# A change to a kernel

A Trainium2 kernel in raw Bass. Each change is traced through the code before it is run; then its result is given, and at the end why.

## The kernel

This version passes the check below. Parts that the changes do not touch are left out, as marked.

~~~python
from contextlib import ExitStack, nullcontext
import numpy as np
import concourse.bass as bass
from concourse import mybir
ALU = mybir.AluOpType
ACT = mybir.ActivationFunctionType
AX = mybir.AxisListType
F32 = mybir.dt.float32
F32R = mybir.dt.float32r
BF16 = mybir.dt.bfloat16
I32 = mybir.dt.int32
U32 = mybir.dt.uint32
P = 128
class Step:
    def __init__(self, m, off, every, count, stop=0):
        self.m, self.off, self.every, self.count, self.stop = m, off, every, count, stop
    def __add__(self, k):
        return Step(self.m, self.off + k, self.every, self.count, self.stop)
    def __sub__(self, k):
        return self + -k
    @property
    def fixed(self):
        return self.m is None
    @property
    def number(self):
        return self.off if self.fixed else self.m * self.every + self.off
    @property
    def exists(self):
        return not self.fixed or 0 <= self.off < self.count
    @property
    def largest(self):
        return self.off if self.fixed else (self.stop - 1) * self.every + self.off
    @property
    def slot(self):
        return self.off % self.every
    def turn(self, n=1, more=0):
        if self.fixed:
            return self.off // self.every * n + more
        return self.m * n + (self.off // self.every * n + more)
    def upto(self, each, n=None):
        n = each if n is None else n
        if self.fixed:
            return self.off * each + n
        return self.m * (self.every * each) + (self.off * each + n)
def build(nc, x, decay, first, mix_k, mix_v, mix_r, wkT, wvT, wrT, woT, w1, b1, w2, b2, wgT, bg, out):
    B, T, C = x.shape
    E, _, F = w1.shape
    CC = C // P
    TC = 256
    NCH = T // TC
    TH = TC // P
    J = B * TH
    N = B * TC
    W = CC * N
# ... lines 55 to 62 stand in the diff
    RECS = 3
    NOWHERE = 1 << 20
    FC = F // P
    PIECES = T // P
    RING = 4
    W1E, W2E = CC * F, FC * C
# ... lines 69 to 72 left out
    xs = nc.dram_tensor("records_dram", (DUMMY + BLK, REC), F32, kind="Internal").ap()
    ys = nc.dram_tensor("expert_out_dram", (2 * TOKENS, C), F32, kind="Internal").ap()
    x1d = nc.dram_tensor("x1_dram", (B, T, C), F32, kind="Internal").ap()
    with ExitStack() as ctx:
        def sb(name, shape, dt=F32, where=ctx):
            return where.enter_context(nc.sbuf_tensor(name, shape, dt))
        def sem(name):
            return ctx.enter_context(nc.semaphore(name))
        ident = sb("ident", [P, P])
        before = sb("before", [P, P])
        ones = sb("ones", [P, P])
        before_h = sb("before_h", [P, P], BF16)
        ones_h = sb("ones_h", [P, P], BF16)
# ... lines 86 to 89 left out
        b1_c = sb("b1_c", [P, E * FC])
        unmix_c = sb("unmix_c", [P, 3, CC])
        bg_b = sb("bg_b", [P, E])
        expert_no = sb("expert_no", [P, E])
# ... lines 94 to 99 stand in the diff
        score = sb("score", [P, NCH * J, 2])
        score_t = sb("score_t", [P, NCH * J, 2])
        pad_rec = sb("pad_rec", [P, REC])
        cnt_f = sb("cnt_f", [P, E])
        cnt_i = sb("cnt_i", [P, E], I32)
        blocks_i = sb("blocks_i", [P, E], I32)
        blocks_f = sb("blocks_f", [P, E])
        ends_f = sb("ends_f", [P, E])
        starts_f = sb("starts_f", [P, E])
        rowbase = sb("rowbase", [P, E])
# ... lines 110 to 121 left out
        ex_t = sb("ex_t", [P, BLOCKS], I32)
        par_t = sb("par_t", [P, BLOCKS], I32)
        rest_f = sb("rest_f", [P, BLOCKS])
        restbase = sb("restbase", [P, E])
        full_t = sb("full_t", [P, BLOCKS], I32)
# ... lines 127 to 132 left out
        phase_a = ExitStack()
        sb("w_slot0_place", [P, 2 * WE], F32, phase_a)
# ... lines 135 to 166 stand in the diff
        hot = sb("hot", [P, J, 2, E], F32, phase_a)
        seen = sb("seen", [P, E], BF16, phase_a)
        newly = sb("newly", [P, E], F32, phase_a)
        picks = sb("picks", [P, J, E], BF16, phase_a)
        rank = sb("rank", [P, J, E], F32, phase_a)
# ... lines 172 to 177 stand in the diff
        k_ps = ps("k_ps", [P, CC, N], phase_a)
        vr_ps = [ps(f"vr_ps{n}", [P, N], phase_a) for n in range(2)]
        wo_ps = ps("wo_ps", [P, TH, C], phase_a)
        small_ps = ps("small_ps", [P, 512], phase_a)
# ... lines 182 to 187 stand in the diff
        phase_b = ExitStack()
        b2_b = sb("b2_b", [P, E * C], F32, phase_b)
        recs = [sb(f"recs{n}", [P, BH, REC], F32, phase_b) for n in range(RING)]
        dest = [sb(f"dest{n}", [P, BH], I32, phase_b) for n in range(RING)]
        xTh = [sb(f"xTh{n}", [P, CC, BLK], F32R, phase_b) for n in range(2)]
        xTl = [sb(f"xTl{n}", [P, CC, BLK], F32R, phase_b) for n in range(2)]
# ... lines 194 to 202 stand in the diff
        res = [sb(f"res{n}", [P, B, C]) for n in range(RING)]
        y2 = [sb(f"y2_{n}", [P, B, C]) for n in range(RING)]
# ... lines 205 to 214 left out
        made, made2, padded = sem("made"), sem("made2"), sem("padded")
# ... lines 216 to 221 left out
        k_done, r_done, v_done, v_out, gate_out = sem("k_done"), sem("r_done"), sem("v_done"), sem("v_out"), sem("gate_out")
        o_carry, o_done, nd_done, nd_opening = (sem(n) for n in ("o_carry", "o_done", "nd_done", "nd_opening"))
# ... lines 224 to 227 left out
        wo_done, res_done, bn_done, mv_done = sem("wo_done"), sem("res_done"), sem("bn_done"), sem("mv_done")
        vare_done, rstd_done, x1_done = sem("vare_done"), sem("rstd_done"), sem("x1_done")
        label_done, cnt_done = sem("label_done"), sem("cnt_done")
        x1T_done, x1T_out, lg_done = sem("x1T_done"), sem("x1T_out"), sem("lg_done")
        route, rank_done, slots = sem("route"), sem("rank_done"), sem("slots")
# ... lines 233 to 238 stand in the diff
        bias1_in, bias1_turned = sem("bias1_in"), sem("bias1_turned")
        rec_in = [sem(f"rec_in{n}") for n in range(RING)]
        y_out = [sem(f"y_out{n}") for n in range(RING)]
        tx_done, txh_done, txl_done = sem("tx_done"), sem("txh_done"), sem("txl_done")
        mm1_done, act_done = sem("mm1_done"), sem("act_done")
        aTh_done, aTl_done = sem("aTh_done"), sem("aTl_done")
        mm2_done, y_done = [sem(f"mm2_done{n}") for n in range(BH)], sem("y_done")
        exp_done, score_done = sem("exp_done"), sem("score_done")
# ... lines 247 to 250 left out
        REC_DMAS = 2 * J * 16
        ROUTE1, ROUTE2 = 2 * J + 3, 7
        def chunks(body):
# ... lines 254 to 271 stand in the diff
            return eng.If(used > u.number) if u.largest >= ALWAYS else nullcontext()
        def pieces(eng, body):
            for n in range(RING):
                body(Step(None, n, RING, PIECES))
# ... lines 276 to 281 left out
        def after(eng, semaphore, value):
            if not isinstance(value, int) or value > 0:
                eng.wait_ge(semaphore, value)
# ... lines 285 to 298 left out
        def phase_b_may_start(eng):
            eng.wait_ge(table_done, 1)
            for n in range(2):
                eng.wait_ge(dummy_out[n], 2 * 16)
            for n in range(RECS):
                eng.wait_ge(rec_out[n], users(n) * REC_DMAS)
                eng.wait_ge(x1_out[n], users(n) * B * 16)
# ... lines 306 to 316 left out
        def _(sp):
# ... lines 318 to 329 left out
            sp.dma_start(b1_rows[:], b1.rearrange("e (c p) -> (e c) p", p=P)).then_inc(bias1_in, 16)
# ... lines 331 to 333 left out
            def load_raw(e):
                sp.dma_start(raw[:, 0:W1E].rearrange("p (c f) -> p c f", c=CC),
                             w1[e].rearrange("(c p) f -> p c f", p=P)).then_inc(raw_in, 16)
                sp.dma_start(raw[:, W1E:WE].rearrange("p (c d) -> p c d", c=FC),
                             w2[e].rearrange("(c p) d -> p c d", p=P)).then_inc(raw_in, 16)
            load_raw(0)
# ... lines 340 to 347 stand in the diff
                if (i - 2).exists:
                    sp.wait_ge(x1_done, (i - 2).upto(J))
                if i.exists:
                    load_chunk(sp, xres[i.slot], x, i, xres_in[i.slot])
                c = i - 2
# ... lines 353 to 368 stand in the diff
                if e == 2:
                    for b in range(B):
                        sp.dma_start(xx[:, :, b, :], x1d[b].rearrange("(q p) c -> p q c", p=P)).then_inc(xx_in, 16)
            used = blocks_in_use(sp)
            for n in range(RING):
                sp.wait_ge(y_out[n], -((n - ALWAYS) // RING) * 16 * BH)
            for n in range(ALWAYS, BLOCKS):
                with sp.If(used > n):
                    sp.wait_ge(y_out[n % RING], (n // RING + 1) * 16 * BH)
# ... lines 378 to 401 left out
        def _(pool):
# ... lines 403 to 407 left out
            pool.wait_ge(made, 2)
            pool.affine_select(out=ident[:], in_=ident[:], compare_op=ALU.not_equal, fill=1.0, base=0,
                               pattern=[[-1, P]], channel_multiplier=1).then_inc(made2, 1)
            pool.affine_select(out=before[:], in_=before[:], compare_op=ALU.is_gt, fill=0.0, base=0,
                               pattern=[[1, P]], channel_multiplier=-1).then_inc(made2, 1)
            pool.memset(ones_h[:], 1.0).then_inc(made2, 1)
            pool.iota(expert_no[:], [[1, E]], base=0, channel_multiplier=0,
                      allow_small_or_imprecise_dtypes=True).then_inc(made2, 1)
            pool.iota(region_no[:], [[REGION, E]], base=0, channel_multiplier=0,
# ... lines 417 to 422 stand in the diff
            pool.memset(pad_rec[:, C:C + 1], float(NOWHERE)).then_inc(padded, 1)
            pool.memset(pad_rec[:, C + 1:REC], -1.0).then_inc(padded, 1)
            def split(e):
                pool.wait_ge(raw_in, 32 * (e + 1))
                pool.tensor_scalar(wx[:, e % 2, 0, :], raw[:], 1.0, 0.0, ALU.mult, ALU.add).then_inc(hi_done, 1)
                pool.wait_ge(hi_done, e)
                pool.tensor_tensor(wx[:, e % 2, 1, :], raw[:], wx[:, e % 2, 0, :].bitcast(F32),
                                   ALU.subtract).then_inc(weights_ready, 1)
# ... lines 431 to 435 left out
            pool.iota(block_f[:], [[1, BLOCKS], [0, E]], base=0, channel_multiplier=0,
                      allow_small_or_imprecise_dtypes=True).then_inc(made, 1)
            pool.iota(block_row[:], [[BLK, BLOCKS]], base=-DUMMY, channel_multiplier=0,
                      allow_small_or_imprecise_dtypes=True).then_inc(made, 1)
# ... lines 440 to 443 left out
            def split_piece(i):
                at = bass.ds(i.number * PIECE, PIECE)
                last = i.fixed and i.number == NCH - 1
# ... lines 447 to 451 left out
            def spread_of(c):
# ... lines 453 to 458 left out
                pool.tensor_tensor(shift[:, c.slot, :], neg_mean[:], rstd[:, c.slot, :], ALU.mult).then_inc(rstd_done, 1)
            def send_records(c):
                at = c.number % RECS
                scattered(pool, c)
                pool.iota(rec[at][:, :, C:C + 1].rearrange("p (b h) a -> p b h a", b=B), [[2 * T, B], [2 * P, TH], [1, 1]],
                          base=2 * TC * c.number, channel_multiplier=2,
                          allow_small_or_imprecise_dtypes=True).then_inc(label_done, 1)
# ... lines 466 to 471 stand in the diff
                        n = 2 * j + k
                        pool.indirect_dma_start(
                            xs, bass.IndirectOffsetOnAxis(ap=slot_i[at][:, n:n + 1], axis=0),
                            rec[at][:, j, :], None, bounds_check=DUMMY - 1,
                            oob_is_err=False).then_inc(rec_out[at], 16)
# ... lines 477 to 521 left out
        def _(pe):
# ... lines 523 to 553 left out
            def score_rows(c):
                if c.exists:
# ... lines 556 to 560 left out
                    for j in range(J):
                        for cc in range(CC):
                            ins = pe.matmul(lg_ps[:, j, :], x1T[:, cc, j * P:(j + 1) * P], wg[:, cc, :],
# ... lines 564 to 590 left out
            def project_out(c, n):
# ... lines 592 to 595 left out
                else:
                    pe.wait_ge(res_done, c.upto(2, 1))
                pe.wait_ge(mixed_done, c.upto(B, n + 1))
                out_project(c, n)
            def transpose_x1(c):
                pe.wait_ge(x1_done, c.upto(J))
                for cc in range(CC):
                    for j in range(J):
# ... lines 604 to 613 stand in the diff
                              start=False, stop=False)
                pe.matmul(rank_ps, ones_h[:], seen[:].unsqueeze(1).broadcast_to([P, J, E]), start=False, stop=True).then_inc(rank_done, 1)
            def step(i):
# ... lines 617 to 624 left out
                else:
# ... lines 626 to 628 left out
                    if i.number == NCH:
                        transpose_x1(routed)
                        project_out(behind, 0)
                        score_rows(routed)
                        project_out(behind, 1)
# ... lines 634 to 641 stand in the diff
                            project_out(behind, 1)
                        score_rows(routed)
# ... lines 644 to 647 left out
                    if routed.exists:
                        rank_picks(routed)
                        if routed.number == NCH - 1:
# ... lines 651 to 657 stand in the diff
                    for f in range(2):
                        terms = [(cc, part, a) for cc in range(CC) for part, a in ((0, xTh), (0, xTl), (1, xTh))]
                        for k, (cc, part, xpart) in enumerate(terms):
                            off = cc * F + (2 * b + f) * P
                            ins = pe.matmul(hT_ps[b][:, f, :], wx[:, s, part, off:off + P], xpart[t.slot % 2][:, cc, :],
                                            start=k == 0, stop=k == len(terms) - 1)
                    ins.then_inc(mm1_done, 1)
            def product2(t, s, h):
                terms = [(fc, a, b) for fc in range(FC) for a, b in ((aTh, 0), (aTh, 1), (aTl, 0))]
                for k, (fc, apart, part) in enumerate(terms):
                    off = W1E + fc * C
# ... lines 669 to 696 stand in the diff
                        pe.wait_ge(aTl_done, t.upto(FC // 2))
                        after(pe, y_done, (t - 1).upto(BH))
                        with pe.If(slot == 0):
# ... lines 700 to 719 stand in the diff
            act.wait_ge(setup_dve, 1)
            act.activation(decay_c, decay_c, ACT.Exp).then_inc(setup_act, 1)
            def upper_weights(n):
                act.wait_ge(scaled[n], 2 * CC)
                act.activation(wq[:, n, :, 0, :, :], wscaled_of(n), ACT.Copy).then_inc(w_hi, 1)
            upper_weights(0)
            def copy_v(c, cc):
                act.wait_ge(v_done, c.upto(CC, cc + 1))
# ... lines 728 to 777 left out
            def step(i):
# ... lines 779 to 801 left out
                    normalise_x1(i - 1)
                if (i + 1).exists and i.number >= 0:
# ... lines 804 to 817 stand in the diff
                        act.wait_ge(mm1_done, u.upto(FC // 2, b + 1))
                        for f in range(2):
                            act.activation(hT_ps[b][:, f, :], hT_ps[b][:, f, :], func,
                                           bias=b1_c[:, bass.ds(expert * FC + (2 * b + f), 1)]).then_inc(act_done, 1)
                    if b > 0:
                        act.wait_ge(act_done, u.upto(FC, 2 * b))
# ... lines 824 to 829 stand in the diff
                if u.exists:
                    with if_used(act, used, u):
                        after(act, txl_done, (u - RING).upto(1))
                        load_records(u)
# ... lines 834 to 844 stand in the diff
                after(act, c_sum2, (i - RING).upto(1))
                flat = score[:].rearrange("p n k -> p (n k)")
                for b in range(B):
                    act.activation(y2[i.slot][:, b, :], yy[i.slot][:, b, C:2 * C], ACT.Copy,
                                   scale=flat[:, bass.ds(column(i, b, 1), 1)]).then_inc(y2_done, 1)
# ... lines 850 to 864 left out
        def _(dve):
# ... lines 866 to 875 left out
            def finish_setup():
# ... lines 877 to 879 left out
                dve.tensor_scalar(decay_c, decay_c, -1.0, None, ALU.mult).then_inc(setup_dve, 1)
                dve.wait_ge(setup_dve, 3)
                dve.tensor_tensor(first_c, first_c, decay_c, ALU.add).then_inc(setup_dve, 1)
                dve.memset(A2[:, :, :, 0:1], 0.0).then_inc(setup_dve, 1)
                for cc in range(CC):
                    dve.tensor_copy(w_row[:, cc, :], decay_c[:, cc:cc + 1].broadcast_to([P, TC])).then_inc(setup_dve, 1)
                dve.memset(seen[:], 0.0).then_inc(setup_dve, 1)
                dve.wait_ge(setup_dve, 6 + CC)
# ... lines 888 to 893 stand in the diff
                else:
                    dve.wait_ge(o_done, (i - 1).upto(CC * B))
                    dve.tensor_copy(o_all[:, :, :, 0:1], o_all[:, :, :, TC:TC + 1]).then_inc(o_carry, 1)
# ... lines 897 to 972 left out
            def numerator(i):
# ... lines 974 to 983 left out
                dve.wait_ge(gate_out, i.upto(CC))
                dve.tensor_tensor(num[:], num[:], gate[i.slot][:], ALU.mult).then_inc(gated_done, 1)
            def statistics(c):
                dve.wait_ge(res_done, c.upto(2))
# ... lines 988 to 991 left out
                for j in range(J):
# ... lines 993 to 998 stand in the diff
                dve.tensor_tensor(spread[:], hot[:], rank[:].unsqueeze(2).broadcast_to([P, J, 2, E]), ALU.mult).then_inc(slots, 1)
                dve.wait_ge(slots, c.upto(ROUTE2, 3))
                dve.tensor_tensor(seen[:], seen[:], newly[:], ALU.add).then_inc(slots, 1)
                dve.wait_ge(slots, c.upto(ROUTE2, 4))
                dve.tensor_reduce(slot_f[:], spread[:], AX.X, ALU.add).then_inc(slots, 1)
                dve.wait_ge(slots, c.upto(ROUTE2, 5))
                scattered(dve, c)
                dve.tensor_copy(slot_i[c.number % RECS][:].rearrange("p (j k) -> p j k", j=J), slot_f[:]).then_inc(slots, 1)
                dve.tensor_copy(rec[c.number % RECS][:, :, C + 1:REC], slot_f[:, :, 1:2]).then_inc(slots, 1)
# ... lines 1008 to 1016 left out
            def step(i):
# ... lines 1018 to 1024 left out
                elif i.number < NCH:
                    stages = [(stabilise, i), (divide, i - 1), (place, i - 3), (accumulate, i), (residual_0, i - 1), (numerator, i),
                              (residual_1, i - 1), (statistics, i - 1), (choose, i - 2), (lower_halves, i + 2)]
                    if i.number == NCH - 1:
                        stages += [(place, i - 2)]
                elif i.number == NCH:
# ... lines 1031 to 1036 stand in the diff
                        stage(c)
            chunks(step)
            step_no = [0]
            def link(ins):
# ... lines 1041 to 1060 stand in the diff
            link(dve.tensor_tensor(past_s[:], past_s[:], past_e[:], ALU.subtract))
            link(dve.tensor_reduce(ex_f[:], past_e[:], AX.X, ALU.add))
            link(dve.tensor_tensor(past_e[:], past_s[:], over(restbase), ALU.mult))
            link(dve.tensor_tensor(past_s[:], past_s[:], over(rowbase), ALU.mult))
            link(dve.tensor_reduce(row_f[:], past_s[:], AX.X, ALU.add))
            link(dve.tensor_reduce(rest_f[:], past_e[:], AX.X, ALU.add))
            link(dve.tensor_tensor(rest_f[:], rest_f[:], block_row[:], ALU.subtract))
            link(dve.tensor_scalar(full_t[:], rest_f[:], float(P + DUMMY), None, ALU.is_gt))
            link(dve.tensor_scalar(real_f[:], ex_f[:], float(E), None, ALU.is_lt))
            link(dve.tensor_tensor(real_f[:], real_f[:], block_row[:], ALU.mult))
            link(dve.scalar_tensor_tensor(out=row_f[:], in0=row_f[:], scalar=float(DUMMY), in1=real_f[:],
                                          op0=ALU.add, op1=ALU.add))
            link(dve.tensor_copy(row_t[:], row_f[:]))
            link(dve.tensor_tensor(own_f[:], row_f[:].unsqueeze(2).broadcast_to([P, BLOCKS, BH]),
# ... lines 1075 to 1126 stand in the diff
            def first_sum(i):
                dve.wait_ge(yy_in[i.slot], i.turn(16, 16))
                after(dve, c_res, (i - RING).upto(B))
                for b in range(B):
                    dve.scalar_tensor_tensor(
                        out=zz[i.slot][:, b, :], in0=yy[i.slot][:, b, 0:C], scalar=flat[:, bass.ds(column(i, b, 0), 1)],
                        in1=xx[:, bass.ds(i.number, 1), b, :].rearrange("p a c -> p (a c)"),
                        op0=ALU.mult, op1=ALU.add).then_inc(c_sum, 1)
# ... lines 1135 to 1155 left out
            last = Step(None, PIECES - 1, RING, PIECES)
# ... lines 1157 to 1176 left out
~~~

## The check

Each version is built for the chip and then run in the instruction-level simulator with its race detector on. The run must end, and the outputs must be finite and agree with the reference within bounds. A version can fail by a data race, a semaphore race, a deadlock, NaN or inf, wrong values, a read of memory that it has not written, or a refusal by the build. The simulator fills memory that was never written with NaN and refuses most reads of bytes that still belong to an earlier tile.

## Change 1, to the kernel above

~~~diff
--- before.py
+++ after.py
@@ -55,8 +55,10 @@
     TOKENS = B * T
     BLK = 256
     BH = BLK // P
-    BLOCKS = (2 * TOKENS + E * (BLK - 1)) // BLK
+    EARLY = 2
+    BLOCKS = EARLY + (2 * TOKENS + E * (BLK - 1)) // BLK
     ALWAYS = 2 * TOKENS // BLK
+    KNOWN = NCH - 3
     REGION = TOKENS + BLK
     DUMMY = E * REGION
     REC = C + 2
@@ -94,6 +96,11 @@
         region_no = sb("region_no", [P, E])
         lane = sb("lane", [P, BH])
         own_f = sb("own_f", [P, BLOCKS, BH])
+        own_early = sb("own_early", [P, EARLY, BH])
+        limit = sb("limit", [P, E])
+        done_f = sb("done_f", [P, E])
+        rest_no = sb("rest_no", [P, E])
+        left_f = sb("left_f", [P, E])
         half_neg = sb("half_neg", [P, J])
         eps_b = sb("eps_b", [P, J])
         top2 = sb("top2", [P, NCH, J, 2])
@@ -135,32 +142,16 @@
         rec = [sb(f"rec{n}", [P, J, REC], F32, phase_a) for n in range(RECS)]
         xin = [sb(f"xin{n}", [P, B, TH, C], F32, phase_a) for n in range(2)]
         xres = [sb(f"xres{n}", [P, B, TH, C], F32, phase_a) for n in range(2)]
-        xh = [sb(f"xh{n}", [P, CC, B, TC + 2], F32R, phase_a) for n in range(2)]
-        xl = [sb(f"xl{n}", [P, CC, B, TC + 2], F32R, phase_a) for n in range(2)]
-        wq = sb("wq", [P, 3, 2, 2, CC, C], F32R, phase_a)
         wo = sb("wo", [P, CC, C], F32, phase_a)
         wg = sb("wg", [P, CC, E], F32, phase_a)
-        w_row = sb("w_row", [P, CC, TC], F32, phase_a)
-        o_all = sb("o_all", [P, CC, B, TC + 1], F32, phase_a)
-        p_all = sb("p_all", [P, CC, B, TC + 1], F32, phase_a)
-        q_all = sb("q_all", [P, CC, B, TC + 1], F32, phase_a)
-        nd = sb("nd", [P, CC, B, TC], F32, phase_a)
-        bonus = sb("bonus", [P, CC, B, TC], F32, phase_a)
-        A2 = sb("A2", [P, CC, B, TC + 1], F32, phase_a)
-        B2 = sb("B2", [P, CC, B, TC + 1], F32, phase_a)
-        v = [sb(f"v{n}", [P, CC, B, TC], F32, phase_a) for n in range(2)]
-        gate = [sb(f"gate{n}", [P, CC, B, TC], F32, phase_a) for n in range(2)]
-        b2v = sb("b2v", [P, CC, B, TC + 1], F32, phase_a)
         num = sb("num", [P, CC, B, TC], F32, phase_a)
         den = sb("den", [P, CC, B, TC], F32, phase_a)
         r0 = sb("r0", [P, CC, B, TC], F32, phase_a)
         newton = sb("newton", [P, CC, B, TC], F32, phase_a)
-        mixed = newton
-        wraw = [nd, bonus, newton]
-        wscaled = [num, den, r0]
-        const_rows = sb("const_rows", [5 * CC, P], F32, phase_a)
-        b1_rows = sb("b1_rows", [E * FC, P], F32, phase_a)
         x1T = sb("x1T", [P, CC, N], F32, phase_a)
+        gate = [sb(f"gate{n}", [P, CC, B, TC], F32, phase_a) for n in range(2)]
+        b2v = sb("b2v", [P, CC, B, TC + 1], F32, phase_a)
+        v = [sb(f"v{n}", [P, CC, B, TC], F32, phase_a) for n in range(2)]
         m8 = sb("m8", [P, J, 8], F32, phase_a)
         i8 = sb("i8", [P, J, 8], U32, phase_a)
         idxf = sb("idxf", [P, J, 2], F32, phase_a)
@@ -172,6 +163,22 @@
         spread = sb("spread", [P, J, 2, E], F32, phase_a)
         slot_f = sb("slot_f", [P, J, 2], F32, phase_a)
         slot_i = [sb(f"slot_i{n}", [P, J * 2], I32, phase_a) for n in range(RECS)]
+        const_rows = sb("const_rows", [5 * CC, P], F32, phase_a)
+        b1_rows = sb("b1_rows", [E * FC, P], F32, phase_a)
+        xh = [sb(f"xh{n}", [P, CC, B, TC + 2], F32R, phase_a) for n in range(2)]
+        xl = [sb(f"xl{n}", [P, CC, B, TC + 2], F32R, phase_a) for n in range(2)]
+        wq = sb("wq", [P, 3, 2, 2, CC, C], F32R, phase_a)
+        w_row = sb("w_row", [P, CC, TC], F32, phase_a)
+        o_all = sb("o_all", [P, CC, B, TC + 1], F32, phase_a)
+        p_all = sb("p_all", [P, CC, B, TC + 1], F32, phase_a)
+        q_all = sb("q_all", [P, CC, B, TC + 1], F32, phase_a)
+        nd = sb("nd", [P, CC, B, TC], F32, phase_a)
+        bonus = sb("bonus", [P, CC, B, TC], F32, phase_a)
+        A2 = sb("A2", [P, CC, B, TC + 1], F32, phase_a)
+        B2 = sb("B2", [P, CC, B, TC + 1], F32, phase_a)
+        mixed = newton
+        wraw = [nd, bonus, newton]
+        wscaled = [num, den, r0]
         def ps(name, shape, where):
             return where.enter_context(nc.psum_tensor(name, shape, F32))
         xT_ps = ps("xT_ps", [P, CC, N], phase_a)
@@ -182,6 +189,7 @@
         lg_ps = small_ps[:, 0:J * E].rearrange("p (j e) -> p j e", j=J)
         rank_ps = small_ps[:, 64:64 + J * E].rearrange("p (j e) -> p j e", j=J)
         cnt_ps = small_ps[:, 128:128 + E]
+        early_ps = small_ps[:, 136:136 + E]
         phase_a.close()
         wx = sb("wx", [P, 2, 2, WE], F32R)
         xx = sb("xx", [P, PIECES, B, C])
@@ -194,9 +202,9 @@
         aTh = [sb(f"aTh{n}", [P, FC, BLK], F32R, phase_b) for n in range(2)]
         aTl = [sb(f"aTl{n}", [P, FC, BLK], F32R, phase_b) for n in range(2)]
         y_sb = [sb(f"y_sb{n}", [P, BH, C], F32, phase_b) for n in range(RING)]
+        y_ps = [ps(f"y_ps{n}", [P, 512], phase_b)[:, 0:C] for n in range(BH)]
         hT_ps = [ps(f"hT_ps{n}", [P, 2, BLK], phase_b) for n in range(FC // 2)]
         xT2_ps = ps("xT2_ps", [P, CC, BLK], phase_b)
-        y_ps = [ps(f"y_ps{n}", [P, 512], phase_b)[:, 0:C] for n in range(BH)]
         phase_b.close()
         yy = [sb(f"yy{n}", [P, B, 2 * C]) for n in range(RING)]
         zz = [sb(f"zz{n}", [P, B, C]) for n in range(RING)]
@@ -233,6 +241,7 @@
         rec_out = [sem(f"rec_out{n}") for n in range(RECS)]
         x1_out = [sem(f"x1_out{n}") for n in range(RECS)]
         dummy_out = [sem(f"dummy_out{n}") for n in range(2)]
+        known, dest_done, rows_clear = sem("known"), sem("dest_done"), sem("rows_clear")
         table, table_done, pads_out = sem("table"), sem("table_done"), sem("pads_out")
         bias_in, hi_done, weights_ready = sem("bias_in"), sem("hi_done"), sem("weights_ready")
         piece_hi, piece_lo = sem("piece_hi"), sem("piece_lo")
@@ -254,18 +263,20 @@
             for n in range(-2, NCH + 2):
                 body(Step(None, n, 2, NCH))
         def blocks_in_line(body):
-            for n in range(-2, BLOCKS + 1):
+            for n in range(EARLY, BLOCKS + 1):
                 body(Step(None, n, RING, BLOCKS))
         LAST = ALWAYS // RING * RING
         def blocks(eng, body):
             plain = lambda n: Step(None, n, RING, BLOCKS)
-            for n in range(-2, RING):
+            for n in range(EARLY, RING):
                 body(plain(n))
             with eng.Fori(1, LAST // RING) as m:
                 for n in range(RING):
                     body(Step(m, n, RING, BLOCKS, LAST // RING))
             for n in range(LAST, BLOCKS + 1):
                 body(plain(n))
+        def early_block(n):
+            return Step(None, n, RING, BLOCKS)
         def blocks_in_use(eng):
             return eng.value_load(ends[0:1, E - 1:E], min_val=ALWAYS, max_val=BLOCKS)
         def if_used(eng, used, u):
@@ -340,8 +351,19 @@
             sp.wait_ge(padded, 3)
             for n in range(2):
                 sp.dma_start(xs[DUMMY + 128 + 64 * n:DUMMY + 192 + 64 * n, :], pad_rec[64 * n:64 * n + 64, :]).then_inc(dummy_out[0], 16)
+            sp.dma_start(xs[0:EARLY * BLK, :].rearrange("(h p) c -> p h c", p=P),
+                         pad_rec[:].unsqueeze(1).broadcast_to([P, EARLY * BH, REC])).then_inc(rows_clear, 16)
+            def load_early():
+                for n in range(RECS):
+                    sp.wait_ge(rec_out[n], len(range(n, KNOWN, RECS)) * REC_DMAS)
+                sp.wait_ge(v_done, Step(None, NCH - 1, 2, NCH).upto(CC))
+                sp.wait_ge(r_done, Step(None, NCH - 1, 2, NCH).upto(CC))
+                for n in range(EARLY):
+                    sp.dma_start(recs[n][:], xs[n * BLK:(n + 1) * BLK, :].rearrange("(h p) c -> p h c", p=P)).then_inc(rec_in[n], 16)
             def step(i):
                 c = i + 2
+                if i.number == NCH:
+                    load_early()
                 if c.exists and (c - 2).exists:
                     sp.wait_ge(xT_done, (c - 2).upto(CC))
                     load_chunk(sp, xin[c.slot], x, c, xin_in[c.slot])
@@ -353,16 +375,15 @@
                 if c.exists:
                     store_chunk(sp, x1d, c, rec[c.number % RECS][:, :, 0:C].rearrange("p (b h) c -> p b h c", b=B), x1_out[c.number % RECS])
             chunks(step)
+            sp.dma_start(b2_b[:], b2.rearrange("(a e) c -> a (e c)", a=1).broadcast_to([P, E * C])).then_inc(bias_in, 16)
+            sp.wait_ge(weights_ready, 1)
+            load_raw(1)
             sp.wait_ge(table, 2)
             for e in range(E):
                 row = sp.value_load(pad_row[0:1, e:e + 1], min_val=0, max_val=DUMMY - BLK)
                 sp.dma_start(xs[bass.ds(row, BLK), :].rearrange("(h p) c -> p h c", p=P),
                              pad_rec[:].unsqueeze(1).broadcast_to([P, BH, REC])).then_inc(pads_out, 16)
             phase_b_may_start(sp)
-            sp.wait_ge(weights_ready, 1)
-            sp.wait_ge(rec_in[0], 16)
-            load_raw(1)
-            sp.dma_start(b2_b[:], b2.rearrange("(a e) c -> a (e c)", a=1).broadcast_to([P, E * C])).then_inc(bias_in, 16)
             for e in range(2, E):
                 sp.wait_ge(weights_ready, e)
                 load_raw(e)
@@ -417,6 +438,10 @@
                       allow_small_or_imprecise_dtypes=True).then_inc(made2, 1)
             pool.iota(lane[:], [[P, BH]], base=0, channel_multiplier=1,
                       allow_small_or_imprecise_dtypes=True).then_inc(made2, 1)
+            pool.iota(own_early[:], [[BLK, EARLY], [P, BH]], base=0, channel_multiplier=1,
+                      allow_small_or_imprecise_dtypes=True).then_inc(made, 1)
+            pool.memset(limit[:, 0:1], float(EARLY * BLK)).then_inc(made, 1)
+            pool.memset(limit[:, 1:E], 0.0).then_inc(made, 1)
             pool.memset(xh[0][:, :, :, 0:1].bitcast(F32), 0.0).then_inc(xh_done, 1)
             pool.memset(xl[0][:, :, :, 0:1].bitcast(F32), 0.0).then_inc(xl_done, 1)
             pool.memset(pad_rec[:, 0:C], 0.0).then_inc(padded, 1)
@@ -466,6 +491,11 @@
                 pool.wait_ge(label_done, c.upto(1))
                 pool.wait_ge(x1_done, c.upto(J))
                 pool.wait_ge(slots, c.upto(ROUTE2))
+                if c.number == 0:
+                    pool.wait_ge(rows_clear, 16)
+                if c.number == KNOWN:
+                    for n in range(EARLY):
+                        pool.wait_ge(rec_in[n], 16)
                 take_wait(pool)
                 for j in range(J):
                     for k in range(2):
@@ -604,10 +634,22 @@
                         ins = pe.transpose(xT_ps[:, cc, j * P:(j + 1) * P],
                                            rec[c.number % RECS][:, j, cc * P:(cc + 1) * P], ident[:])
                     ins.then_inc(x1T_done, 1)
+            def turn_early(n):
+                if n == 0:
+                    pe.wait_ge(res_done, Step(None, NCH - 1, 2, NCH).upto(2))
+                else:
+                    pe.wait_ge(txl_done, n)
+                pe.wait_ge(rec_in[n], 16)
+                for cc in range(CC):
+                    for h in range(BH):
+                        ins = pe.transpose(xT2_ps[:, cc, h * P:(h + 1) * P], recs[n][:, h, cc * P:(cc + 1) * P], ident[:])
+                ins.then_inc(tx_done, 1)
             def rank_picks(c):
                 if c.number == 0:
                     pe.wait_ge(halves_made, 1)
                 pe.wait_ge(route, c.upto(ROUTE1))
+                if c.number == KNOWN:
+                    pe.matmul(early_ps, ones_h[:], seen[:], start=True, stop=True).then_inc(known, 1)
                 pe.matmul(rank_ps, before_h[:], picks[:], start=True, stop=False)
                 for j in range(J - 1):
                     pe.matmul(rank_ps[:, j + 1:J, :], ones_h[:], picks[:, j:j + 1, :].broadcast_to([P, J - 1 - j, E]),
@@ -634,8 +676,12 @@
                     else:
                         if behind.exists:
                             project_out(behind, 0)
+                        if i.number > NCH:
+                            turn_early(0)
                         if routed.exists:
                             transpose_x1(routed)
+                        if i.number > NCH:
+                            turn_early(1)
                         if ahead.exists:
                             project_r(ahead)
                         if behind.exists:
@@ -651,7 +697,6 @@
                             pe.wait_ge(slots, routed.upto(ROUTE2, 4))
                             pe.matmul(cnt_ps, ones_h[:], seen[:], start=True, stop=True).then_inc(cnt_done, 1)
             chunks(step)
-            phase_b_may_start(pe)
             def product1(t, s):
                 for b in range(FC // 2):
                     after(pe, aTl_done, (t - 1).upto(FC // 2, b + 1))
@@ -669,28 +714,54 @@
                     ins = pe.matmul(y_ps[h], apart[t.slot % 2][:, fc, h * P:(h + 1) * P], wx[:, s, part, off:off + C],
                                     start=k == 0, stop=k == len(terms) - 1)
                 ins.then_inc(mm2_done[h], 1)
+            def turn_records(u):
+                pe.wait_ge(rec_in[u.slot], u.turn(16, 16))
+                after(pe, txl_done, (u - 1).upto(1))
+                for cc in range(CC):
+                    for h in range(BH):
+                        ins = pe.transpose(xT2_ps[:, cc, h * P:(h + 1) * P], recs[u.slot][:, h, cc * P:(cc + 1) * P], ident[:])
+                ins.then_inc(tx_done, 1)
+            def first_product(u):
+                expert = pe.value_load(ex_t[0:1, bass.ds(u.number, 1)], min_val=0, max_val=E - 1)
+                slot = expert % 2
+                pe.wait_ge(txl_done, u.upto(1))
+                pe.wait_ge(weights_ready, expert + 1)
+                with pe.If(slot == 0):
+                    product1(u, 0)
+                with pe.Else():
+                    product1(u, 1)
+            def early_products():
+                last = Step(None, NCH - 1, 2, NCH)
+                pe.wait_ge(nd_done, last.upto(CC))
+                pe.wait_ge(gate_out, last.upto(CC))
+                pe.wait_ge(v_out, last.upto(CC))
+                pe.wait_ge(weights_ready, 1)
+                pe.wait_ge(txl_done, 1)
+                product1(early_block(0), 0)
+                pe.wait_ge(txl_done, 2)
+                product1(early_block(1), 0)
+                pe.wait_ge(aTl_done, early_block(0).upto(FC // 2))
+                for h in range(BH):
+                    product2(early_block(0), 0, h)
+                phase_b_may_start(pe)
+                turn_records(early_block(2))
+                pe.wait_ge(aTl_done, early_block(1).upto(FC // 2))
+                pe.wait_ge(y_done, early_block(0).upto(BH))
+                for h in range(BH):
+                    product2(early_block(1), 0, h)
+                turn_records(early_block(3))
+                first_product(early_block(2))
+            early_products()
             used = blocks_in_use(pe)
             def block_step(t):
                 u = t + 2
                 if u.exists:
                     with if_used(pe, used, u):
-                        pe.wait_ge(rec_in[u.slot], u.turn(16, 16))
-                        after(pe, txl_done, (u - 1).upto(1))
-                        for cc in range(CC):
-                            for h in range(BH):
-                                ins = pe.transpose(xT2_ps[:, cc, h * P:(h + 1) * P], recs[u.slot][:, h, cc * P:(cc + 1) * P], ident[:])
-                        ins.then_inc(tx_done, 1)
+                        turn_records(u)
                 u = t + 1
                 if u.exists:
                     with if_used(pe, used, u):
-                        expert = pe.value_load(ex_t[0:1, bass.ds(u.number, 1)], min_val=0, max_val=E - 1)
-                        slot = expert % 2
-                        pe.wait_ge(txl_done, u.upto(1))
-                        pe.wait_ge(weights_ready, expert + 1)
-                        with pe.If(slot == 0):
-                            product1(u, 0)
-                        with pe.Else():
-                            product1(u, 1)
+                        first_product(u)
                 if t.exists:
                     with if_used(pe, used, t):
                         slot = pe.value_load(par_t[0:1, bass.ds(t.number, 1)], min_val=0, max_val=1)
@@ -700,20 +771,14 @@
                             product2(t, 0, 0)
                         with pe.Else():
                             product2(t, 1, 0)
-                        if t.fixed and t.number == 0:
+                        full = pe.value_load(full_t[0:1, bass.ds(t.number, 1)], min_val=0, max_val=1)
+                        with pe.If(full == 0):
+                            pe.sem_inc(mm2_done[1], 1)
+                        with pe.Else():
                             with pe.If(slot == 0):
                                 product2(t, 0, 1)
                             with pe.Else():
                                 product2(t, 1, 1)
-                        else:
-                            full = pe.value_load(full_t[0:1, bass.ds(t.number, 1)], min_val=0, max_val=1)
-                            with pe.If(full == 0):
-                                pe.sem_inc(mm2_done[1], 1)
-                            with pe.Else():
-                                with pe.If(slot == 0):
-                                    product2(t, 0, 1)
-                                with pe.Else():
-                                    product2(t, 1, 1)
             blocks_in_line(block_step)
         @block.scalar
         def _(act):
@@ -804,14 +869,11 @@
                     for cc in range(CC):
                         copy_v(i + 1, cc)
             chunks(step)
-            phase_b_may_start(act)
-            act.wait_ge(pads_out, 16 * E)
+            act.wait_ge(score_done, 1)
+            act.activation(score_t[:, :, 0:1], score_t[:, :, 0:1], ACT.Exp).then_inc(exp_done, 1)
             def load_records(u):
                 row = act.value_load(row_t[0:1, bass.ds(u.number, 1)], min_val=0, max_val=DUMMY)
                 act.dma_start(recs[u.slot][:], xs[bass.ds(row, BLK), :].rearrange("(h p) c -> p h c", p=P)).then_inc(rec_in[u.slot], 16)
-            load_records(Step(None, 0, RING, BLOCKS))
-            act.wait_ge(score_done, 1)
-            act.activation(score_t[:, :, 0:1], score_t[:, :, 0:1], ACT.Exp).then_inc(exp_done, 1)
             def activate(u, expert, func):
                 for b in range(FC // 2 + 1):
                     if b < FC // 2:
@@ -824,6 +886,21 @@
                         for h in range(BH):
                             after(act, mm2_done[h], (u - 2).upto(1))
                         act.activation(aTh[u.slot % 2][:, 2 * b - 2:2 * b, :], hT_ps[b - 1][:], ACT.Copy).then_inc(aTh_done, 1)
+            def activate_block(u):
+                expert = act.value_load(ex_t[0:1, bass.ds(u.number, 1)], min_val=0, max_val=E - 1)
+                with act.If(expert % 2 == 0):
+                    activate(u, expert, ACT.Gelu)
+                with act.Else():
+                    activate(u, expert, ACT.Silu)
+            activate(early_block(0), 0, ACT.Gelu)
+            activate(early_block(1), 0, ACT.Gelu)
+            phase_b_may_start(act)
+            act.wait_ge(pads_out, 16 * E)
+            load_records(early_block(2))
+            load_records(early_block(3))
+            act.wait_ge(txl_done, early_block(0).upto(1))
+            load_records(early_block(4))
+            activate_block(early_block(2))
             used = blocks_in_use(act)
             def block_step(t):
                 u = t + 3
@@ -834,11 +911,7 @@
                 u = t + 1
                 if u.exists:
                     with if_used(act, used, u):
-                        expert = act.value_load(ex_t[0:1, bass.ds(u.number, 1)], min_val=0, max_val=E - 1)
-                        with act.If(expert % 2 == 0):
-                            activate(u, expert, ACT.Gelu)
-                        with act.Else():
-                            activate(u, expert, ACT.Silu)
+                        activate_block(u)
             blocks(act, block_step)
             def second_outputs(i):
                 act.wait_ge(yy_in[i.slot], i.turn(16, 16))
@@ -888,6 +961,33 @@
                 dve.wait_ge(made2, 9)
                 dve.wait_ge(bias1_turned, 1)
                 dve.tensor_copy(b1_c[:], small_ps[:, 256:256 + E * FC]).then_inc(bias1_done, 1)
+            def halves(u, own):
+                dve.wait_ge(tx_done, u.upto(1))
+                after(dve, mm1_done, (u - 2).upto(FC // 2))
+                dve.tensor_copy(xTh[u.slot % 2][:], xT2_ps[:]).then_inc(txh_done, 1)
+                after(dve, y_out[u.slot], u.turn(16 * BH))
+                for h in range(BH):
+                    dve.scalar_tensor_tensor(
+                        out=dest[u.slot][:, h:h + 1], in0=recs[u.slot][:, h, C + 1:REC],
+                        scalar=own[:, :, h:h + 1].rearrange("p a b -> p (a b)"),
+                        in1=recs[u.slot][:, h, C:C + 1], op0=ALU.is_equal, op1=ALU.add).then_inc(dest_done, 1)
+                dve.wait_ge(txh_done, u.upto(1))
+                dve.tensor_tensor(xTl[u.slot % 2][:], xT2_ps[:], xTh[u.slot % 2][:].bitcast(F32),
+                                  ALU.subtract).then_inc(txl_done, 1)
+            def lower_parts(u):
+                for h in range(BH):
+                    after(dve, mm2_done[h], (u - 2).upto(1))
+                for b in range(FC // 2):
+                    dve.wait_ge(aTh_done, u.upto(FC // 2, b + 1))
+                    dve.tensor_tensor(aTl[u.slot % 2][:, 2 * b:2 * b + 2, :], hT_ps[b][:],
+                                      aTh[u.slot % 2][:, 2 * b:2 * b + 2, :].bitcast(F32),
+                                      ALU.subtract).then_inc(aTl_done, 1)
+            def outputs(u, expert):
+                after(dve, y_out[u.slot], u.turn(16 * BH))
+                for h in range(BH):
+                    dve.wait_ge(mm2_done[h], u.upto(1))
+                    dve.tensor_tensor(y_sb[u.slot][:, h, :], y_ps[h], b2_b[:, bass.ds(expert * C, C)],
+                                      ALU.add).then_inc(y_done, 1)
             def stabilise(i):
                 if i.fixed and i.number == 0:
                     dve.memset(o_all[:, :, :, 0:1], LOWEST).then_inc(o_carry, 1)
@@ -993,6 +1093,12 @@
                     dve.bn_aggr(mv[:, j, :], stats[:, j, :]).then_inc(mv_done, 1)
             def place(c):
                 dve.wait_ge(rank_done, c.upto(1))
+                if c.number == KNOWN:
+                    dve.wait_ge(made, 7)
+                    dve.wait_ge(known, 1)
+                    dve.tensor_tensor(done_f[:], early_ps, limit[:], ALU.min).then_inc(known, 1)
+                    dve.wait_ge(known, 2)
+                    dve.tensor_tensor(rest_no[:], region_no[:], done_f[:], ALU.add).then_inc(known, 1)
                 dve.tensor_tensor(rank[:], rank_ps, region_no[:].unsqueeze(1).broadcast_to([P, J, E]), ALU.add).then_inc(slots, 1)
                 dve.tensor_reduce(newly[:], picks[:].rearrange("p j e -> p e j"), AX.X, ALU.add).then_inc(slots, 1)
                 dve.wait_ge(slots, c.upto(ROUTE2, 2))
@@ -1031,6 +1137,8 @@
                     stages = [(divide, i - 1), (residual_0, i - 1), (choose, i - 2), (residual_1, i - 1), (statistics, i - 1),
                               (place, i - 2)]
                 else:
+                    for n in range(EARLY):
+                        halves(early_block(n), own_early[:, n:n + 1])
                     stages = [(choose, i - 2), (place, i - 2)]
                 for stage, c in stages:
                     if c.exists:
@@ -1041,20 +1149,29 @@
                 step_no[0] += 1
                 ins.then_inc(table, 1)
                 dve.wait_ge(table, step_no[0])
-            dve.wait_ge(made, 4)
+            dve.wait_ge(made, 7)
             dve.wait_ge(cnt_done, 1)
             link(dve.tensor_copy(cnt_f[:], cnt_ps))
             link(dve.tensor_tensor(pad_row[:], cnt_f[:], region_no[:], ALU.add))
-            link(dve.tensor_scalar(cnt_i[:], cnt_f[:], 1.0, float(BLK - 1), ALU.max, ALU.add))
+            dve.tensor_tensor(score_t[:, :, 0:1], top2[:].rearrange("p i j k -> p (i j) k")[:, :, 1:2],
+                              top2[:].rearrange("p i j k -> p (i j) k")[:, :, 0:1], ALU.subtract).then_inc(score_done, 1)
+            dve.wait_ge(known, 3)
+            link(dve.tensor_tensor(left_f[:], cnt_f[:], done_f[:], ALU.subtract))
+            link(dve.tensor_scalar(cnt_i[:], left_f[:], 1.0, float(BLK - 1), ALU.max, ALU.add))
             link(dve.tensor_scalar(blocks_i[:], cnt_i[:], BLK.bit_length() - 1, None, ALU.logical_shift_right))
             link(dve.tensor_copy(blocks_f[:], blocks_i[:]))
-            link(dve.tensor_tensor_scan(ends_f[:], ones[:, 0:E], blocks_f[:], 0.0, ALU.mult, ALU.add))
+            link(dve.tensor_tensor_scan(ends_f[:], ones[:, 0:E], blocks_f[:], float(EARLY), ALU.mult, ALU.add))
             link(dve.tensor_tensor(starts_f[:], ends_f[:], blocks_f[:], ALU.subtract))
             link(dve.tensor_copy(ends[:], ends_f[:]))
-            link(dve.scalar_tensor_tensor(out=rowbase[:], in0=starts_f[:], scalar=-float(BLK), in1=region_no[:],
+            link(dve.scalar_tensor_tensor(out=rowbase[:], in0=starts_f[:], scalar=-float(BLK), in1=rest_no[:],
                                           op0=ALU.mult, op1=ALU.add))
-            link(dve.scalar_tensor_tensor(out=restbase[:], in0=starts_f[:], scalar=float(BLK), in1=cnt_f[:],
+            link(dve.scalar_tensor_tensor(out=restbase[:], in0=starts_f[:], scalar=float(BLK), in1=left_f[:],
                                           op0=ALU.mult, op1=ALU.add))
+            dve.wait_ge(exp_done, 1)
+            link(dve.tensor_scalar(score[:, :, 1:2], score_t[:, :, 0:1], 1.0, None, ALU.add))
+            link(dve.reciprocal(score[:, :, 0:1], score[:, :, 1:2]))
+            link(dve.tensor_tensor(score[:, :, 1:2], score_t[:, :, 0:1], score[:, :, 0:1], ALU.mult))
+            lower_parts(early_block(0))
             over = lambda a: a[:].unsqueeze(1).broadcast_to([P, BLOCKS, E])
             link(dve.tensor_tensor(past_s[:], block_f[:], over(starts_f), ALU.is_ge))
             link(dve.tensor_tensor(past_e[:], block_f[:], over(ends_f), ALU.is_ge))
@@ -1075,52 +1192,29 @@
                                    lane[:].unsqueeze(1).broadcast_to([P, BLOCKS, BH]), ALU.add))
             link(dve.tensor_scalar(ex_t[:], ex_f[:], float(E - 1), None, ALU.min))
             link(dve.tensor_scalar(par_t[:], ex_t[:], 1, None, ALU.bitwise_and))
-            dve.tensor_tensor(score_t[:, :, 0:1], top2[:].rearrange("p i j k -> p (i j) k")[:, :, 1:2],
-                              top2[:].rearrange("p i j k -> p (i j) k")[:, :, 0:1], ALU.subtract).then_inc(score_done, 1)
             dve.tensor_copy(cnt_f[:], cnt_f[:]).then_inc(table_done, 1)
+            lower_parts(early_block(1))
+            dve.wait_ge(bias_in, 16)
+            outputs(early_block(0), 0)
             phase_b_may_start(dve)
+            halves(early_block(2), own_f[:, 2:3])
+            halves(early_block(3), own_f[:, 3:4])
+            lower_parts(early_block(2))
             used = blocks_in_use(dve)
             def block_step(t):
                 u = t - 1
                 if u.exists:
                     with if_used(dve, used, u):
                         expert = dve.value_load(ex_t[0:1, bass.ds(u.number, 1)], min_val=0, max_val=E - 1)
-                        if u.fixed and u.number == 0:
-                            dve.wait_ge(bias_in, 16)
-                        after(dve, y_out[u.slot], u.turn(16 * BH))
-                        for h in range(BH):
-                            dve.wait_ge(mm2_done[h], u.upto(1))
-                            dve.tensor_tensor(y_sb[u.slot][:, h, :], y_ps[h], b2_b[:, bass.ds(expert * C, C)],
-                                              ALU.add).then_inc(y_done, 1)
+                        outputs(u, expert)
                 u = t + 2
                 if u.exists:
                     with if_used(dve, used, u):
-                        dve.wait_ge(tx_done, u.upto(1))
-                        after(dve, mm1_done, (u - 2).upto(FC // 2))
-                        dve.tensor_copy(xTh[u.slot % 2][:], xT2_ps[:]).then_inc(txh_done, 1)
-                        after(dve, y_out[u.slot], u.turn(16 * BH))
-                        for h in range(BH):
-                            dve.scalar_tensor_tensor(
-                                out=dest[u.slot][:, h:h + 1], in0=recs[u.slot][:, h, C + 1:REC],
-                                scalar=own_f[:, bass.ds(u.number, 1), h:h + 1].rearrange("p a b -> p (a b)"),
-                                in1=recs[u.slot][:, h, C:C + 1], op0=ALU.is_equal, op1=ALU.add).then_inc(table, 1)
-                        dve.wait_ge(txh_done, u.upto(1))
-                        dve.tensor_tensor(xTl[u.slot % 2][:], xT2_ps[:], xTh[u.slot % 2][:].bitcast(F32),
-                                          ALU.subtract).then_inc(txl_done, 1)
+                        halves(u, own_f[:, bass.ds(u.number, 1)])
                 u = t + 1
                 if u.exists:
                     with if_used(dve, used, u):
-                        for h in range(BH):
-                            after(dve, mm2_done[h], (u - 2).upto(1))
-                        for b in range(FC // 2):
-                            dve.wait_ge(aTh_done, u.upto(FC // 2, b + 1))
-                            dve.tensor_tensor(aTl[u.slot % 2][:, 2 * b:2 * b + 2, :], hT_ps[b][:],
-                                              aTh[u.slot % 2][:, 2 * b:2 * b + 2, :].bitcast(F32),
-                                              ALU.subtract).then_inc(aTl_done, 1)
-            dve.wait_ge(exp_done, 1)
-            link(dve.tensor_scalar(score[:, :, 1:2], score_t[:, :, 0:1], 1.0, None, ALU.add))
-            link(dve.reciprocal(score[:, :, 0:1], score[:, :, 1:2]))
-            link(dve.tensor_tensor(score[:, :, 1:2], score_t[:, :, 0:1], score[:, :, 0:1], ALU.mult))
+                        lower_parts(u)
             blocks(dve, block_step)
             dve.wait_ge(xx_in, 16 * B)
             flat = score[:].rearrange("p n k -> p (n k)")
~~~

### Trace

1. Hunks in order.
- Sizes: `EARLY = 2`, two more `BLOCKS`, `KNOWN = NCH - 3`.
- New SBUF tensors `own_early`, `limit`, `done_f`, `rest_no`, `left_f`.
- Phase A SBUF is reordered: `gate`, `b2v`, `v` move down, and `const_rows`, `b1_rows`, `xh`, `xl`, `wq` and others move behind `slot_i`.
- PSUM: `early_ps` at columns 136 on; `y_ps` is allocated before `hT_ps` and `xT2_ps`.
- Semaphores `known`, `dest_done`, `rows_clear`; block loops start at `EARLY`.
- SP: clears `xs[0:512]`, adds `load_early`, and moves `b2_b` and `load_raw(1)` to directly after `chunks(step)`.
- Pool: `made` gains three increments; `send_records` gains two waits.
- PE: `turn_early`, the `known` matmul, `early_products`.
- ACT: early activations; later record loads.
- DVE: `halves`, `lower_parts`, `outputs`; table arithmetic on `left_f`; scores moved up.

2. Which shapes hold? The PSUM tensors of phase A are `xT_ps` CC·N, `k_ps` CC·N, two of N, `wo_ps` 2C and `small_ps` 512. With C=256 and B=2 (N=512, CC=2) they make 1024+1024+1024+512+512 = 4096 words, exactly 8 banks. `cnt_ps` at 128 with `early_ps` at 136 suggests E=8. With FC=8, `hT_ps` takes 4 banks. These are inferred sizes, since the shape lines are not shown. T=2048 gives NCH=8 and KNOWN=5.

3. PSUM in the new order: `y_ps` takes banks 0-1 (old `xT_ps`), `hT_ps` banks 2-5 (old `k_ps`, `vr_ps`), `xT2_ps` bank 6 (old `wo_ps`). Is each free? `turn_early(0)` waits `res_done` of the last chunk, which closes bank 6. `early_products` waits `nd_done`, `gate_out` and `v_out` of the last chunk, which covers banks 2-5. Banks 0-1 are first written by `product2(early_block(0), ...)` behind `aTl_done`, whose DVE increments follow `wait_ge(cnt_done, 1)`, after the last routing. `early_ps` shares bank 7 with `rank_ps`; its matmul has `start=True`, but `rank_ps` starts a new group after it, so no open sum loses its bits. The bank 7 accesses rest on `route`, `rank_done`, `slots` and other waits. No fault seen.

4. Can the early loads deadlock? Pool at chunk 5 waits `rec_in[0]` and `rec_in[1]`. SP reaches `load_early` at i=8 after storing chunk 5, then waits `rec_out` for chunks 0-4: lengths 2, 2, 1. Chunk 5 would add to `rec_out[2]`, but Pool sends it only after `rec_in`, so no foreign increment meets that wait. `v_done` and `r_done` of chunk 7 come from projections ahead of the routing. DVE `halves` for block 1 needs `turn_early(1)`, behind `transpose_x1(7)`, behind `x1_done`; DVE issued `statistics` of chunk 7 one step earlier. No cycle in the printed lines.

5. Is `xs[0:512]` correct? The clear ends before chunk 0 scatters (`rows_clear`). Records of chunks 0-4 are seen, and chunk 5 goes only after the loads. `done_f` is min(count, 512) for expert 0 and 0 for the others; later blocks start at `rest_no`. With count 300, done is 300 and later records land from row 300, which the rest blocks read. With count 700, done is 512. The pads begin at `cnt_f + region_no`, which equals `region_no` + done + left. The scan starts at 2, and the bound on `BLOCKS` gains 2. Values agree.

6. `made`: DVE waits 7, which is 2 + 3 + `block_f` + `block_row`, matching the old 4 plus 3. The scores read `top2` after `choose`, and `lower_parts(early_block(0))` follows `halves`. The semaphores hold.

7. Where do phase B tensors fall? Words from the start of phase A: `w_slot0_place` 2·WE = 8192; three `rec` of 1032 → 11288; `xin` → 13336; `xres` → 15384; `wo` → 15896; `wg` → 15912; `num`, `den`, `r0`, `newton` → 20008; `x1T` → 21032; `gate` → 23080; `b2v` → 24108; `v` → 26156. Then `m8` → 26188, `i8` → 26220, `idxf` → 26228, `hot` → 26292, `seen` → 26296, `newly` → 26304, `picks` → 26320, `rank` → 26352, `spread` → 26416, `slot_f` → 26424, `slot_i` → 26448. `const_rows` and `b1_rows` → 26704, then `xh` and `xl` → 30832. Alignment may add a few words.

8. Phase B from the same start: `wx` 16384, `xx` 16·2·256 = 8192 → 24576, `b2_b` 2048 → 26624, and `recs` 516 each, so `recs0` and `recs1` occupy 26624-27656. Is `load_early` safe? Those bytes are `b1_rows` and `xh`; `b1_rows` was used in setup, and `v_done` and `r_done` of the last chunk order the projections that read `xh`. This also supports the inferred sizes. `xTh` and `xTl` (28696-30744) fall on `xh` and `xl` too.

9. Is the moved `b2_b` safe? It covers 24576-26624, which is most of `v` and then `m8`, `i8`, `idxf`, `hot`, `seen`, `newly`, `picks`, `rank`, `spread`, `slot_f` and `slot_i`. The new place is `chunks(step)` followed at once by `sp.dma_start(b2_b[:], ...)`. The last wait before it is `sp.wait_ge(x1_done, (i - 2).upto(J))` at i=9, that is `x1_done` of chunk 7. For `v` this is late enough, because x1 of chunk 7 derives from its numerator. For the routing buffers it is not: PE still has to run `transpose_x1` and `score_rows` on chunk 7, and only then does DVE run `choose` and `place` for it, which write `m8`, `hot`, `picks`, `rank`, `spread` and `slot_f`, and read and update `seen`. Pool's scatter for chunk 7 reads its `slot_i` later still.

10. Does anything else order that DMA? Before the change it stood behind `phase_b_may_start(sp)`, whose `table_done` and `rec_out` waits cover all of this. That call now follows it. `load_raw(1)`'s wait on `weights_ready` also comes after. `bias_in` is waited on by DVE only before `outputs`, long after `place`. So the transfer's writes and the DVE accesses have no order in either direction.

11. Would other sizes rescue it? `recs` begins where `b2_b` ends and is loaded earlier still, so it must lie past `slot_i`. A 2048-word `b2_b` directly below then avoids the routing buffers only if `xx` already ends past 26448. T=4096 would give that, but `wx`, `xx`, `b2_b`, `recs`, `xTh`/`xTl`, `aTh`/`aTl` and `y_sb` add to 16384+16384+2048+2064+8+2048+8192+2048 = 49176 words. With `raw` of 4096 that is 53272, above the 53248 words of the usable 208 KiB the Trainium skill's SBUF page gives. T=1024 would put `recs` at 22528, on live `gate` and `b2v`.

12. Remaining places: `split(1)` writes `wx` slot 1 over `rec` and `xin`; Pool's guarding lines are left out. The `own_early` slice keeps three dims, as `halves` needs.

13. Weighing: the early block arithmetic, the PSUM moves and the semaphore counts hold. The moved bias load lands on live routing buffers with no order, on every schedule, given the inferred sizes. The detector should report that overlap before wrong values surface from `seen`. The forecast is a data race between the `b2_b` DMA and DVE or Pool use of the last routing buffers.

Verdict before the run: it fails with a data race (chance of passing: 17 in 100).

### Result

The version read memory that it had not written, or went out of bounds.

~~~text
RuntimeError: Attempt to read data for sbuf tensor m8 (id: 79) accessed memory that's potentially conflicting with
  - b2_b (line 80, 
~~~

## Trying a fix

Step 9 already found this: the `b2_b` load that the change moved directly behind `chunks(step)` lands on live routing buffers. The message names that pair, a read of `m8` (id 79) refused for `b2_b` (line 80, where the text is cut). Step 10's missing order must be supplied, through the last scatter's read of `slot_i`.

~~~diff
--- before.py
+++ after.py
@@ -376,5 +376,4 @@
                     store_chunk(sp, x1d, c, rec[c.number % RECS][:, :, 0:C].rearrange("p (b h) c -> p b h c", b=B), x1_out[c.number % RECS])
             chunks(step)
-            sp.dma_start(b2_b[:], b2.rearrange("(a e) c -> a (e c)", a=1).broadcast_to([P, E * C])).then_inc(bias_in, 16)
             sp.wait_ge(weights_ready, 1)
             load_raw(1)
@@ -385,4 +384,5 @@
                              pad_rec[:].unsqueeze(1).broadcast_to([P, BH, REC])).then_inc(pads_out, 16)
             phase_b_may_start(sp)
+            sp.dma_start(b2_b[:], b2.rearrange("(a e) c -> a (e c)", a=1).broadcast_to([P, E * C])).then_inc(bias_in, 16)
             for e in range(2, E):
                 sp.wait_ge(weights_ready, e)
~~~

`table_done` follows the last `choose` and `place`, and the `rec_out` waits cover the last reads of `slot_i`, so the bias load meets no live buffer. No cycle arises: DVE gives `table_done` before it waits for `bias_in`, and no wait inside `phase_b_may_start` needs the bias. The remaining risk is a second fault in the early `recs`, `xTh` or `aTh` writes, or in left-out Pool lines around `split(1)` and the output scatter, now that `load_raw(1)` runs earlier. Chance of passing: 77 in 100.

The patched version passed the check.

The pass shows that the load behind `phase_b_may_start(sp)` meets no live buffer and closes no wait cycle; the patched version was not run on a chip. The patch cures the fault. It gives up the bias load's overlap with the last routing and table work, one line of the change; `load_raw(1)` stays early. The patch moves that one line and nothing else, so the pass bears out that its place was the fault; it says nothing of other layouts.

## Why change 1 failed

The rule that decides the case is the check's own: it refuses most reads of bytes that another tile has taken. Before the change the bias load stood behind `phase_b_may_start(sp)`, whose `table_done` wait follows DVE's last `place` and whose `rec_out` waits cover Pool's last scatter. After the change its last wait was for `x1_done` of chunk 7, which does not order it against DVE's later use of `m8`. A chip could be harmed too (not run): the Trainium skill's architecture page calls unsynchronised access to the same memory a real hazard.

The trace in hindsight. Step 13 went wrong: "The detector should report that overlap before wrong values surface". It assumed that an unordered overlap of two differently named tensors is reported as a data race. The printed check also "refuses most reads of bytes that still belong to an earlier tile". That check applies when two tensors share an address, and the run shows that it also fires when the tile that took the bytes is the one of the later phase. The trace never compared the two checks. Step 9 could have led there: it has `choose` and `place` write the routing buffers after the DMA may start, and although the body of `choose` is left out, a buffer that is written there is presumably read afterwards.

Step 9's list also leaves out `const_rows` (26448-26576) and the start of `b1_rows`, which `b2_b` covers too on the inferred sizes; they serve setup, so no harm is seen in the printed lines. Step 12's open question about `split(1)` is not settled by the printed lines; the patched version keeps that order and passes.

To carry over. When a load into a later phase's tensor is moved ahead of the phase barrier, add up both layouts in words and check that every old tensor beneath it has had its last read and its last write before the load's own waits are met. If a tensor beneath it is still to be read, expect this simulator's check on tile ownership to be able to fire before the race detector.
